# A change to a kernel

A Trainium2 kernel in raw Bass. Each change is traced through the code before it is run; then its result is given, and at the end why.

## The inputs

From the reference program:

~~~python
kernel_name = 'mk_conv_preact_d2_conv_nchw128_r2_3a5c0e'
~~~

The reference program's inputs, by name, type and shape:

~~~text
x: float32 [8, 64, 80, 80]
L0_conv_w_off: float32 [18, 64, 3, 3]
L0_conv_b_off: float32 [18]
L0_conv_w_conv: float32 [64, 64, 3, 3]
L0_conv_b_conv: float32 [64]
L1_conv_gamma: float32 [64]
L1_conv_beta: float32 [64]
L1_conv_w1: float32 [128, 64]
L1_conv_b1: float32 [128]
L1_conv_w2: float32 [64, 128]
L1_conv_b2: float32 [64]
~~~

## The kernel

This version passes the check below. Parts that the changes do not touch are left out, as marked.

~~~python
import itertools
from contextlib import ExitStack
import numpy as np
import concourse.bass as bass
from concourse import mybir
F32 = mybir.dt.float32
BF16 = mybir.dt.bfloat16
F16 = mybir.dt.float16
I32 = mybir.dt.int32
ALU = mybir.AluOpType
ACT = mybir.ActivationFunctionType
AX = mybir.AxisListType
N_IMG, C, H, W = 8, 64, 80, 80
PAIRS = N_IMG // 2
PX = H * W
P = 2 * C
TAPS = 9
GEN = 9
HID = 2 * C
WP = W + 2
HP = H + 2
BAND = 8
BANDS = H // BAND
LAST = PAIRS * BANDS
BPX = BAND * W
TILES = BPX // 128
NT = BANDS * TILES
ROWS = 4
CPX = ROWS * W
CHUNKS = H // ROWS
EPS = 1e-5
ENTRY = 2 * C
IMG_ENTRIES = W + PX
X0 = W + 1
SEG = 16
SPR = W // SEG
SLOTS = P // SEG
NSEG = H * SPR
AHEAD = 64
MAGIC = 12582912.0
STAT = 400
PIECES = 4
PIECE = PX // PIECES
PART = 4
LN_SHIFT = 2.0 ** 30
XBUFS = PAIRS
RING = 3
HALF_NT = NT // 2
ZRING = 3
_COLS = {}
_n = 0
for _name, _w in [("ident", P), ("group", P), ("selz", 12), ("grid", NT * 2), ("blk", 32), ("hash_hi", 32),
                  ("hash_lo", 32), ("tri", H), ("pair", H), ("iota", NSEG), ("place", 2 * SPR), ("one", 1),
                  ("order", SPR), ("lower", GEN * GEN)]:
    _COLS[_name] = (_n, _n + _w)
    _n += _w
N_CONST = _n
def constants():
    c = np.zeros((P, N_CONST), np.float32)
    def put(name, a):
        c[:a.shape[0], _COLS[name][0]:_COLS[name][1]] = a
    put("ident", np.eye(P))
    k = np.arange(P)
    put("group", 0.5 * (k[:, None] // 2 == k[None, :] // 2))
    sel = np.zeros((P, 3, 4))
    for j in range(4):
        for dy in range(3):
            for part in (0, C):
                sel[part + PART * (3 * j + dy):part + PART * (3 * j + dy) + 3, dy, j] = 1.0
    sel = sel.reshape(P, 12)
    put("selz", sel)
    line = np.linspace(-1.0, 1.0, H, dtype=np.float32)
    pixel = np.arange(NT)[None, :] * P + k[:, None]
    put("grid", np.stack([line[pixel // W], line[pixel % W]], -1).reshape(P, NT * 2))
    blk = np.zeros((P, 32))
    blk[k, k // C] = 1.0
    put("blk", blk)
    code = np.random.RandomState(7).randint(1, 1 << 16, C)
    for name, part in (("hash_hi", code // 256 * 256), ("hash_lo", code % 256)):
        m = np.zeros((P, 32))
        m[k, k // C] = np.tile(part, 2)
        put(name, m)
    h = np.arange(H)
    put("tri", (h[:, None] < h[None, :]) * 1.0)
    put("pair", (h[:, None] == h[None, :]) * 1.0 + (h[:, None] + 1 == h[None, :]))
    put("iota", np.tile(np.arange(NSEG), (P, 1)))
    first = h[:, None] * W + np.arange(SPR) * SEG
    put("place", np.concatenate([first, first % W], 1))
    put("one", np.ones((P, 1)))
    put("order", h[:, None] * SPR + np.arange(SPR))
    j = np.arange(GEN)
    put("lower", np.tile((j[None, :] < j[:, None]).reshape(1, -1) * 1.0, (P, 1)))
    return c
class Chain:
    def __init__(self, eng, sem):
        self.eng, self.sem, self.n = eng, sem, 0
    def link(self, ins):
        ins.then_inc(self.sem, 1)
        self.n += 1
        self.eng.wait_ge(self.sem, self.n)
A_LEAD, D_LAG = 12, 14
NORM_IN = A_LEAD + 1
NORM_X1 = BANDS + 2
STAT_SLOTS = (-17, -16, -15, -15)
MAPS = D_LAG + BANDS
FIRST_SLOT, END_SLOT = -NORM_IN - 1, BANDS * (PAIRS - 1) + MAPS + 5
SHIFTS = [3 + 3 * (b % ZRING == 0 and b > 0) + 3 * (b % ZRING == ZRING - 1) + (b == 0) + (b == BANDS - 1) for b in range(BANDS)]
ZFULL = 3000
def shifts_before(i, u):
    return sum(SHIFTS[k % BANDS] if k >= BANDS else 3 for k in range(i) if k % 2 == u)
def inside_all(i):
    return i if 0 <= i < LAST else None
def at_slot(s, offset):
    q, rest = divmod(s - offset, BANDS)
    return q if rest == 0 and 0 <= q < PAIRS else None
def program(nc, x_d, w_off_d, b_off_d, w_conv_d, b_conv_d, gamma_d, beta_d, w1_d, b1_d, w2_d, b2_d, const_d, tables, sums, kmap_d, out_d):
    with ExitStack() as ctx:
        def sb(name, shape, dt=F32):
            return ctx.enter_context(nc.sbuf_tensor(name, shape, dt))
        def sem(name):
            return ctx.enter_context(nc.semaphore(name))
        cst = sb("cst", [P, N_CONST])
        def const(name, rows=P):
            a, b = _COLS[name]
            return cst[0:rows, a:b]
        off_lhs = sb("off_lhs", [P, P])
        selz_h = sb("selz_h", [P, 12], F16)
        b_off_raw = sb("b_off_raw", [P, 2 * TAPS])
        conv_lhs = sb("conv_lhs", [P, 2, TAPS, C], F16)
        conv_scale = sb("conv_scale", [P, 4])
        ident_h = sb("ident_h", [P, P], F16)
        w1_dup = sb("w1_dup", [P, HID])
        w1_gain = sb("w1_gain", [P, 2, HID])
        w2_lhs = sb("w2_lhs", [HID, C])
        vec = sb("vec", [P, 8])
        b_conv, gamma, beta, b1, b2, b_both = (vec[:, k:k + 1] for k in range(6))
        grid_b = const("grid").rearrange("p (t o) -> p t o", o=2)
        hash_lhs = sb("hash_lhs", [P, 2, 32], BF16)
        blk_bf = sb("blk_bf", [P, 32], BF16)
        xb = [sb(f"xb{k}", [P, X0 + PX + 2 * W]) for k in range(XBUFS)]
        g_band = sb("g_band", [P, BPX])
        d_band = sb("d_band", [P, 2, BPX])
        m_band = sb("m_band", [96, BPX])
        e_band = sb("e_band", [P, 2, BPX])
        hid = sb("hid", [P, 2, 2, CPX])
        tok = sb("tok", [P, 2, TILES, 2, C])
        zband = sb("zband", [P, 2, BAND, WP], F16)
        zmoved = sb("zmoved", [P, (ZRING * BAND + 2) * W], F16)
        zeros_h = sb("zeros_h", [P, W], F16)
        zero_rows = sb("zero_rows", [W, C])
        gat = sb("gat", [P, 2, TILES, 2, 2 * ENTRY])
        idx_i = sb("idx_i", [P, NT, 2], I32)
        wgt = sb("wgt", [P, NT * 2, 4])
        wsplit = sb("wsplit", [P, TILES, 2, 2, C], F16)
        wring = sb("wring", [P, 2, RING * BAND + 2, WP], F16)
        xd = sb("xd", [P, 42, 42])
        up = sb("up", [P, BAND, 42])
        hsum = up[:].rearrange("p h w -> p (h w)")[:, 0:BAND * (W // 2)]
        s_band = sb("s_band", [P, BPX], BF16)
        q_band = sb("q_band", [P, BPX], BF16)
        raw = xb[PAIRS - 1]
        at = 0
        w_off_raw = raw[:, at:at + 2 * TAPS * TAPS]
        at += 2 * TAPS * TAPS
        conv_raw = raw[:, at:at + C * TAPS]
        at += C * TAPS
# ... lines 167 to 214 left out
        def windows(dy):
            return bass.AP(patch[:].tensor, patch[:, 0, dy, 0:1].offset,
                           [list(patch[:].ap[0]), [1, 3], [3 * (SEG + 2), SLOTS], [1, SEG]])
        def split_pixels(t):
            return t.rearrange("p j (s w) -> p j s w", s=SLOTS)
        def band_of(buf, b):
            return buf[:, X0 + b * BPX:X0 + (b + 1) * BPX]
        def chunk_of(buf, b, k):
            return buf[:, X0 + (2 * b + k) * CPX:X0 + (2 * b + k + 1) * CPX]
        ps = ctx.enter_context(nc.psum_tensor("ps", [P, 8, 512], F32))
        flat = ps[:, :, :].rearrange("p b n -> p (b n)")
        TURN, CONV, TWO, FFN, SMALL = 0, 2, 4, 6, 7
# ... lines 227 to 256 left out
        def pair_rows(q, u):
            return BANDS // 2 * (q + 1)
        @block.sync
        def _(sp):
            sp.dma_start(cst[:, :], const_d).then_inc(c_in, 16)
            def load_x(q):
                for k in range(PIECES):
                    sp.dma_start(xb[q % XBUFS][:, X0 + k * PIECE:X0 + (k + 1) * PIECE], x_d[q][:, k * PIECE:(k + 1) * PIECE])\
                      .then_inc(x_in[q % XBUFS][k], 16)
# ... lines 266 to 293 left out
            def shift_taps(i):
                b, u = i % BANDS, i % 2
                at = 1 + BAND * (b % ZRING)
                if i < BANDS:
                    sp.wait_ge(z_sb, AHEAD + i + 1)
                    for dx in range(3):
                        sp.dma_start(zfull[dx:P - 16:PART, (1 + b * BAND) * W:(1 + (b + 1) * BAND) * W].rearrange("p (h w) -> p h w", w=W),
                                     zband[dx:P - 16:PART, u, :, dx:dx + W]).then_inc(z_shift[u], 16)
                    return
                copies = [(at, 0, BAND)]
                if b % ZRING == 0 and b > 0:
                    copies.append((1 + BAND * ZRING, 0, 1))
                if b % ZRING == ZRING - 1:
                    copies.append((0, BAND - 1, 1))
                sp.wait_ge(z_sb, AHEAD + i + 1)
                sp.wait_ge(off_ps, AHEAD + (i if b == 0 else i - 1))
                for to, first, rows in copies:
                    for dx in range(3):
                        sp.dma_start(zmoved[dx:P - 16:PART, to * W:(to + rows) * W].rearrange("p (h w) -> p h w", w=W),
                                     zband[dx:P - 16:PART, u, first:first + rows, dx:dx + W]).then_inc(z_shift[u], 16)
                if b == 0:
                    sp.dma_start(zmoved[0:P - 16, 0:W], zeros_h[0:P - 16, :]).then_inc(z_shift[u], 16)
                if b == BANDS - 1:
                    sp.dma_start(zmoved[0:P - 16, (at + BAND) * W:(at + BAND + 1) * W], zeros_h[0:P - 16, :]).then_inc(z_shift[u], 16)
            def store_sums(i):
                q, b = divmod(i, BANDS)
                sp.wait_ge(m_sb, AHEAD + 2 * i + 2)
                if b == 0 and q:
                    sp.wait_ge(maps_in, 16 * 4 * q)
                for k in (2, 1, 0):
                    sp.dma_start(sums[k][:, b * BPX:(b + 1) * BPX], m_band[32 * k:32 * k + 2, :]).then_inc(m_out, 16)
            def store_y(i):
                q, b = divmod(i, BANDS)
                u = i % 2
                sp.wait_ge(y_ok, AHEAD + 2 * i + 2)
                sp.dma_start(out_d[q][:, b * BPX:(b + 1) * BPX], e_band[:, u]).then_inc(y_out[u], 16)
            def load_maps(q):
                sp.wait_ge(m_out, AHEAD + 16 * 3 * BANDS * (q + 1))
                for kind in range(3):
                    sp.dma_start(maps[:, kind], sums[kind].rearrange("i (h w) -> h i w", w=W)).then_inc(maps_in, 16)
                sp.dma_start(below[0:H - 1], sums[1][:, W:PX].rearrange("i (h w) -> h i w", w=W)).then_inc(maps_in, 16)
            def store_counts(q):
                sp.wait_ge(kmap_ok, q + 1)
                sp.dma_start(kmap_d.rearrange("(h w) i -> h (w i)", w=W), kmap_px[:].rearrange("p w i -> p (w i)")).then_inc(kmap_out, 16)
            def special(q):
                sp.wait_ge(lst_ok, q + 1)
                runs_here = sp.value_load(runs[0:1, 0:1], min_val=1, max_val=NSEG // SLOTS)
                before = sp.value_load(runs[0:1, 1:2], min_val=0, max_val=NSEG // SLOTS * PAIRS)
                sp.wait_ge(kmap_out, 16 * (q + 1))
                with sp.Fori(0, runs_here) as i:
                    for slot in range(SLOTS):
                        px = sp.value_load(lst[0:1, bass.ds(i * SLOTS + slot, 1)], min_val=0, max_val=PX - SEG)
                        if slot == 0:
                            sp.wait_ge(r_done, AHEAD + before + i)
                        sp.dma_start(counts_b[slot * SEG:(slot + 1) * SEG, :], kmap_d[bass.ds(px, SEG), :]).then_inc(counts_in, 16)
            for s in range(FIRST_SLOT, END_SLOT):
                a, m = inside_all(s + A_LEAD), inside_all(s - D_LAG)
                if s == -10:
                    load_x(1)
                if s == 0:
                    load_x(2)
                if s == BANDS // 2:
                    sp.wait_ge(ready, 3)
                    sp.wait_ge(off_ps, AHEAD + BANDS)
                    load_x(3)
                if at_slot(s, MAPS) is not None:
                    load_maps(at_slot(s, MAPS))
                if at_slot(s, MAPS + 3) is not None:
                    store_counts(at_slot(s, MAPS + 3))
                if a is not None and a % BANDS == 1 and a > BANDS:
                    shift_taps(a - 1)
                if a is not None:
                    store_tokens(a)
                if m is not None:
                    store_sums(m)
                    store_y(m)
                if a is not None and (a % BANDS > 0 or a == 0):
                    shift_taps(a)
                if at_slot(s, MAPS + 4) is not None:
                    special(at_slot(s, MAPS + 4))
        @block.gpsimd
        def _(pool):
            for counter in (d_ok, z_ps, t_ps, wtok_ok, z_sb, z_high, tok_ok, w_sb, w_ps, x1_ok, m_ps, m_sb, feat_ok, h_sb, f_ps, y_ok, e_ok,
                            r_done, conv_ps, off_ps, *tok_out, m_out, *z_shift, *y_out):
                pool.sem_inc(counter, AHEAD)
            nc.gpsimd.memset(zero_rows[:, :], 0.0).then_inc(pool_zero, 1)
            nc.gpsimd.memset(zeros_h[:, :], 0.0).then_inc(pool_zero, 1)
            nc.gpsimd.memset(zband[:], 0.0).then_inc(pool_zero, 1)
            nc.gpsimd.memset(zmoved[:, :], 0.0).then_inc(pool_zero, 1)
            nc.gpsimd.memset(zfull, 0.0).then_inc(pool_zero, 1)
            nc.gpsimd.memset(wring[:], 0.0).then_inc(pool_zero, 1)
            nc.gpsimd.memset(patch[:], 0.0).then_inc(pool_zero, 1)
            for k in range(PAIRS - 1):
                nc.gpsimd.memset(xb[k][:, 0:X0], 0.0).then_inc(pool_zero, 1)
                nc.gpsimd.memset(xb[k][:, X0 + PX:], 0.0).then_inc(pool_zero, 1)
            pool.wait_ge(table_zero, 16 * 4 * PAIRS)
            for n in range(LAST):
                q, b, u = n // BANDS, n % BANDS, n % 2
                if b == 0:
                    for k in range(2):
                        pool.wait_ge(tok_out[k], AHEAD + 16 * 4 * pair_rows(q, k))
                if b % 5 == 0:
                    pool.wait_ge(idx_ok, 2 * q + b // 5 + 1)
                pool.wait_ge(wtok_ok, AHEAD + n - 1)
                for t in range(TILES):
                    for im in range(2):
                        pool.indirect_dma_start(gat[:, u, t, im, :], None, tables[q][:, :],
                                                bass.IndirectOffsetOnAxis(ap=idx_i[:, b * TILES + t, im:im + 1], axis=0))\
                            .then_inc(gat_in[u], 16)
        @block.scalar
        def _(act):
            own = Chain(act, act_own)
            act.preload_act_table_set("natural_log_exp_and_others")
            act.wait_ge(c_in, 16)
            act.wait_ge(pool_zero, 3)
            def rsqrt_seed(src, mid, dst, given, taken, count):
                act.wait_ge(given, count)
                own.link(nc.scalar.activation(mid, src, ACT.Ln))
                nc.scalar.activation(dst, mid, ACT.Exp, scale=-0.5).then_inc(taken, 1)
# ... lines 413 to 437 left out
            def to_ring(n):
# ... lines 439 to 444 left out
                image = flat[:, TURN * 512:TURN * 512 + BPX].bitcast(F16).rearrange("p (i h w) -> p i h w", i=2, w=W)
                if n % RING == 0 and b > 0:
                    nc.scalar.activation(wring[:, :, 0, 1:1 + W], wring[:, :, RING * BAND, 1:1 + W], ACT.Copy)
                    nc.scalar.activation(wring[:, :, RING * BAND + 1, 1:1 + W], image[:, :, 0, :], ACT.Copy)
# ... lines 449 to 481 left out
            def special(q):
                x, sv = xb[q], svs[:, q % 2]
                act.wait_ge(lst_ok, q + 1)
                act.wait_ge(pool_zero, 7 + 2 * (PAIRS - 1))
                act.wait_ge(ready, 3)
                for u in range(2):
                    act.wait_ge(y_out[u], AHEAD + 16 * pair_rows(q, u))
                runs_here = act.value_load(runs[0:1, 0:1], min_val=1, max_val=NSEG // SLOTS)
                before = act.value_load(runs[0:1, 1:2], min_val=0, max_val=NSEG // SLOTS * PAIRS)
                with act.Fori(0, runs_here) as i:
                    batch = before + i
                    px = []
                    for slot in range(SLOTS):
                        px.append(act.value_load(lst[0:1, bass.ds(i * SLOTS + slot, 1)], min_val=0, max_val=PX - SEG))
                        if slot == 0:
                            act.wait_ge(r_done, AHEAD + before + i)
                        act.wait_ge(lst_ok, q + 1)
                        ins = nc.scalar.activation(patch[:, slot], x[:, bass.ds(px[slot] + X0 - W - 1, 3 * W)].rearrange(
                            "p (r w) -> p r w", w=W)[:, :, 0:SEG + 2], ACT.Identity, bias=sv[:, 8:9], scale=sv[:, 7:8])
                    ins.then_inc(r_act, 1)
                    act.wait_ge(r_dve, batch * 6 + 1)
                    for dy in range(3):
                        ins = nc.scalar.activation(split_pixels(gsq[:, 3 * dy:3 * dy + 3]), windows(dy), ACT.Square)
                    ins.then_inc(r_act, 1)
                    act.wait_ge(r_dve, batch * 6 + 3)
                    nc.scalar.activation(rn[:, 1], rn[:, 0], ACT.Ln, scale=LN_SHIFT).then_inc(ln_r, 1)
                    act.wait_ge(ln_r, batch + 1)
                    nc.scalar.activation(rn[:, 2], rn[:, 1], ACT.Exp, scale=-0.5).then_inc(r_act, 1)
                    act.wait_ge(r_dve, batch * 6 + 4)
                    nc.scalar.activation(sel[:, 0], sim[:, :, :], ACT.Exp).then_inc(r_act, 1)
                    act.wait_ge(r_pe, batch * 4 + 3)
                    for im in range(2):
                        ins = nc.scalar.activation(hid_sp[:, im, :], ps[:, im, 0:P], ACT.Relu, bias=b1)
                    ins.then_inc(r_act, 1)
                    act.wait_ge(r_done, AHEAD + batch + 1)
                    for slot in range(SLOTS):
                        act.dma_start(out_d[q][:, bass.ds(px[slot], SEG)], y_sp[:, slot * SEG:(slot + 1) * SEG]).then_inc(y_fix, 16)
            for s in range(FIRST_SLOT, END_SLOT):
                n, a, m = inside_all(s), inside_all(s + A_LEAD), inside_all(s - D_LAG)
                a1, m1 = inside_all(s + 1 + A_LEAD), inside_all(s + 1 - D_LAG)
                norm, norm_in = at_slot(s, NORM_X1), at_slot(s, -NORM_IN)
                if m is not None:
# ... lines 524 to 542 left out
                if norm is not None:
                    rsqrt_seed(sv[:, 11:12], sv[:, 5:6], sv[:, 12:13], ln_in, ln_out, 2 * norm + 2)
                if m1 is not None:
                    features(m1)
                    own_term(m1)
                if a1 is not None:
                    normalised(a1)
# ... lines 550 to 552 left out
        def _(v):
# ... lines 554 to 560 left out
            v.wait_ge(setup_dve, 4)
            def next_stats(q, first, end):
                for n in range(first, end):
                    v.wait_ge(x_in[q][(n * STAT) // PIECE], 16)
                    ins = nc.vector.bn_stats(stats_a[:, n * 6:(n + 1) * 6], xb[q][:, X0 + n * STAT:X0 + (n + 1) * STAT])
                if end == 16:
                    link(ins)
# ... lines 568 to 580 left out
            def input_norm_begin(q):
                link(nc.vector.bn_aggr(sa[:, 0:2], stats_a[:, :]))
                nc.vector.tensor_copy(sa[:, 18:20], sa[:, 0:2]).then_inc(grp_in_a, 1)
# ... lines 584 to 609 left out
            def late_setup():
                link(nc.vector.tensor_copy(ident_h[:, :], const("ident")))
                link(nc.vector.tensor_reduce(conv_scale[:, 0:1], conv_raw[:, :], AX.X, ALU.max))
                link(nc.vector.tensor_reduce(conv_scale[:, 1:2], conv_raw[:, :], AX.X, ALU.min))
                link(nc.vector.scalar_tensor_tensor(out=conv_scale[:, 0:1], in0=conv_scale[:, 1:2], scalar=-1.0, in1=conv_scale[:, 0:1],
                                                    op0=ALU.mult, op1=ALU.max))
                link(nc.vector.tensor_scalar(conv_scale[:, 2:3], conv_scale[:, 0:1], 1e-30, 1.0 / 256, ALU.max, ALU.mult))
                link(nc.vector.reciprocal(conv_scale[:, 3:4], conv_scale[:, 2:3]))
                dup = conv_dup[:, :].rearrange("p (t a c) -> p t a c", t=TAPS, a=2)
                for a in range(2):
                    ins = nc.vector.tensor_scalar(dup[:, :, a, :], conv_raw[0:C, :].rearrange("p (c t) -> p t c", t=TAPS),
                                                  conv_scale[0:C, 3:4], None, ALU.mult)
                ins.then_inc(ready, 1)
                v.wait_ge(setup_pe, 3)
                turned = flat[:, 0:TAPS * C]
                link(nc.vector.tensor_copy(conv_lhs[:, 0].rearrange("p t c -> p (t c)"), turned))
                link(nc.vector.tensor_tensor(conv_lhs[:, 1].rearrange("p t c -> p (t c)"), turned,
                                             conv_lhs[:, 0].rearrange("p t c -> p (t c)"), ALU.subtract))
                link(nc.vector.tensor_copy(w1_dup[:, :], ps[:, 3, 0:P]))
                nc.vector.memset(xb[PAIRS - 1][:, 0:X0], 0.0)
                nc.vector.memset(xb[PAIRS - 1][:, X0 + PX:], 0.0)
                nc.vector.tensor_copy(w2_lhs[:, :], ps[:, 2, 0:C]).then_inc(ready, 1)
            def low_sums(i):
                v.wait_ge(z_high, AHEAD + i + 1)
                low = zband[C:P, i % 2, :, 1:1 + W].rearrange("p (k r) w -> p k r w", k=2)
                nc.vector.tensor_tensor(low, ps[C:P, TWO:TWO + 2, 0:CPX].rearrange("p k (r w) -> p k r w", w=W), low,
                                        ALU.subtract).then_inc(z_sb, 1)
            def positions(i):
                b = i % BANDS
                t0 = b % (BANDS // 2) * TILES
                v.wait_ge(off_ps, AHEAD + i + 1)
                offs = ps[:, FFN, 0:4 * TILES].rearrange("p (t i o) -> p t i o", i=2, o=2)
                for im in range(2):
                    ins = nc.vector.scalar_tensor_tensor(
                        out=pos[:, 2 * t0:2 * (t0 + TILES), :].rearrange("p (t i) o -> p t i o", i=2)[:, :, im], in0=offs[:, :, im],
                        scalar=1.0 / TAPS, in1=grid_b[:, b * TILES:(b + 1) * TILES, :], op0=ALU.mult, op1=ALU.add)
                ins.then_inc(pos_ok, 1)
                v.wait_ge(pos_ok, i + 1)
            def indices(q, half):
                t0 = half * HALF_NT
                link(nc.vector.tensor_scalar(pos[:], pos[:], 1.0, 0.5 * (W - 1), ALU.add, ALU.mult))
                link(nc.vector.tensor_scalar(cell[:], pos[:], -0.5, 0.0, ALU.add, ALU.max))
                link(nc.vector.tensor_scalar(cell[:], cell[:], float(W - 2), MAGIC, ALU.min, ALU.add))
                link(nc.vector.tensor_scalar(cell[:], cell[:], MAGIC, None, ALU.subtract))
                link(nc.vector.tensor_tensor(tent[:, 0], pos[:], cell[:], ALU.subtract))
                link(nc.vector.tensor_scalar(tent[:, 1], tent[:, 0], 1.0, None, ALU.subtract))
                tf = tent[:].rearrange("p a t o -> p (a t o)")
                link(nc.vector.scalar_tensor_tensor(out=tf, in0=tf, scalar=-1.0, in1=tf, op0=ALU.mult, op1=ALU.min))
                link(nc.vector.tensor_scalar(tent[:], tent[:], 1.0, 0.0, ALU.add, ALU.max))
                link(nc.vector.tensor_scalar(ent[:], cell[:, :, 1], float(W), None, ALU.mult))
                link(nc.vector.tensor_tensor(ent[:], ent[:], cell[:, :, 0], ALU.add))
                for im in range(2):
                    link(nc.vector.tensor_scalar(idx_i[:, t0:t0 + HALF_NT, im], ent[:].rearrange("p (t i) -> p t i", i=2)[:, :, im],
                                                 float(im * IMG_ENTRIES + W), None, ALU.add))
                for dx in range(2):
                    for dy in range(2):
                        ins = nc.vector.tensor_tensor(wgt[:, 2 * t0:2 * (t0 + HALF_NT), 2 * dx + dy], tent[:, dx, :, 0], tent[:, dy, :, 1],
                                                      ALU.mult)
                        if dx + dy < 2:
                            link(ins)
                ins.then_inc(idx_ok, 1)
                v.wait_ge(idx_ok, 2 * q + half + 1)
            def weighted(n, half):
                u, b = n % 2, n % BANDS
                if half == 0:
                    v.wait_ge(gat_in[u], 16 * 2 * TILES * (n // 2 + 1))
                g = gat[:, u].rearrange("p t i (k c) -> p (t i k) c", c=C)[:, 4 * TILES * half:4 * TILES * (half + 1)]
                at = b * 2 * TILES + TILES * half
                wb = wgt[:, at:at + TILES, :].rearrange("p t k -> p (t k)").unsqueeze(2).broadcast_to([P, 4 * TILES, C])
                return nc.vector.tensor_tensor(g, g, wb, ALU.mult)
            def add_columns(n):
                g2 = gat[:, n % 2].rearrange("p t i (k c) -> p (t i) k c", k=2)
                return nc.vector.tensor_tensor(g2[:, :, 0, :], g2[:, :, 0, :], g2[:, :, 1, :], ALU.add)
            def add_rows(n):
                g2 = gat[:, n % 2].rearrange("p t i (k c) -> p (t i) k c", k=2)
                nc.vector.tensor_tensor(g2[:, :, 0, 0:C], g2[:, :, 0, 0:C], g2[:, :, 0, C:2 * C], ALU.add).then_inc(corners_ok, 1)
# ... lines 686 to 743 left out
            def norm_bias(q):
                v.wait_ge(gain_ps, q + 1)
                nc.vector.tensor_scalar(b1_gain[:, q % 2, :], ps[:, FFN:FFN + 2, 0], b1, None, ALU.add).then_inc(bias_ok, 1)
# ... lines 747 to 797 left out
            def marks(q):
                link(nc.vector.tensor_scalar(fl[:, 0], kmap[:], 1.0, None, ALU.is_gt))
                link(nc.vector.tensor_scalar(fl[:, 1], maps[:, 2], 1e-20, None, ALU.is_lt))
                link(nc.vector.tensor_tensor(fl[:, 0], fl[:, 0], fl[:, 1], ALU.max))
                code = maps[:, 1]
                def mark_both():
                    for a in range(2):
                        link(nc.vector.tensor_tensor(fl[:, 0, :, a:W - 1 + a], fl[:, 0, :, a:W - 1 + a], fl[:, 1, :, 0:W - 1], ALU.max))
                def mark_segments(n):
                    link(nc.vector.tensor_reduce(segi[:, n], fl[:, 0].rearrange("p i (s w) -> p i s w", w=SEG), AX.X, ALU.max))
                    return nc.vector.tensor_tensor(seg[:, n], segi[:, n, 0], segi[:, n, 1], ALU.max)
                link(nc.vector.tensor_tensor(fl[:, 1, :, 0:W - 1], code[:, :, 0:W - 1], code[:, :, 1:W], ALU.is_equal))
                mark_both()
                link(mark_segments(0))
                link(nc.vector.tensor_tensor(fl[:, 0], code, below[:], ALU.is_equal))
                for a, b in ((0, 1), (1, 0)):
                    link(nc.vector.tensor_tensor(fl[:, 1, :, 0:W - 1], code[:, :, a:W - 1 + a], below[:, :, b:W - 1 + b], ALU.is_equal))
                    mark_both()
                mark_segments(1).then_inc(sm_dve, 1)
# ... lines 817 to 835 left out
            def listed(q):
                v.wait_ge(sm_pe, 5 * q + 5)
                link(nc.vector.tensor_copy(lst_fb[:, :], ps[0:1, SMALL, 0:NSEG]))
                link(nc.vector.tensor_copy(lst[:, :], lst_fb[:, :]))
                link(nc.vector.tensor_reduce(cum[:, 1:2], ps[0:1, TWO, 0:SPR], AX.X, ALU.add))
                link(nc.vector.tensor_scalar(cum[:, 1:2], cum[:, 1:2], (SLOTS - 1) / 2, 1.0 / SLOTS, ALU.add, ALU.mult))
                link(nc.vector.tensor_scalar(cum[:, 1:2], cum[:, 1:2], MAGIC, MAGIC, ALU.add, ALU.subtract))
                link(nc.vector.tensor_scalar(cum[:, 1:2], cum[:, 1:2], 1.0, None, ALU.max))
                link(nc.vector.tensor_copy(runs[:, 0:1], cum[:, 1:2]))
                link(nc.vector.tensor_copy(runs[:, 1:2], cum[:, 0:1]))
                nc.vector.tensor_tensor(cum[:, 0:1], cum[:, 0:1], cum[:, 1:2], ALU.add).then_inc(lst_ok, 1)
                v.wait_ge(lst_ok, q + 1)
            def special(q):
# ... lines 849 to 851 left out
                with v.Fori(0, runs_here) as i:
                    batch = before + i
                    LINKS = 29
# ... lines 855 to 890 left out
                    for _ in range(2):
                        rlink(nc.vector.tensor_tensor(rn[:, 3], rn[:, 2], rn[:, 2], ALU.mult))
                        rlink(nc.vector.tensor_tensor(rn[:, 3], rn[:, 3], rn[:, 0], ALU.mult))
                        rlink(nc.vector.tensor_scalar(rn[:, 3], rn[:, 3], -0.5, 1.5, ALU.mult, ALU.add))
                        rlink(nc.vector.tensor_tensor(rn[:, 2], rn[:, 2], rn[:, 3], ALU.mult))
                    rlink(nc.vector.tensor_tensor(rn[:, 4], rn[:, 5], rn[:, 2], ALU.mult))
                    nc.vector.tensor_tensor(sim[:].rearrange("p i j -> p j i"), rn[:, 4],
                                            rn[:, 2, GEN // 2, :].unsqueeze(1).broadcast_to([P, GEN, 2]), ALU.mult).then_inc(r_dve, 1)
                    v.wait_ge(r_dve, batch * 6 + 4)
                    s_i = sim[:].unsqueeze(2).broadcast_to([P, 2, GEN, GEN])
                    s_j = sim[:].unsqueeze(3).broadcast_to([P, 2, GEN, GEN])
                    rlink(nc.vector.tensor_tensor(cmp[:, 0], s_i, s_j, ALU.is_gt))
                    rlink(nc.vector.tensor_tensor(cmp[:, 1], s_i, s_j, ALU.is_equal))
                    low = const("lower")
                    for im in range(2):
                        rlink(nc.vector.tensor_tensor(cmp[:, 1, im].rearrange("p a b -> p (a b)"),
                                                      cmp[:, 1, im].rearrange("p a b -> p (a b)"), low, ALU.mult))
                    rlink(nc.vector.tensor_tensor(cmp[:, 0], cmp[:, 0], cmp[:, 1], ALU.add))
                    rlink(nc.vector.tensor_reduce(sel[:, 1], cmp[:, 0], AX.X, ALU.add))
                    v.wait_ge(counts_in, (batch + 1) * (16 * SLOTS))
                    rlink(nc.vector.tensor_tensor(sel[:, 2], sel[:, 1],
                                                  counts_b[:, :].unsqueeze(2).broadcast_to([P, 2, GEN]), ALU.is_lt))
                    v.wait_ge(r_act, batch * 5 + 4)
                    rlink(nc.vector.tensor_tensor(sel[:, 3], sel[:, 2], sel[:, 0], ALU.mult))
                    rlink(nc.vector.tensor_reduce(dent[:, 0], sel[:, 3], AX.X, ALU.add))
                    rlink(nc.vector.tensor_scalar(dent[:, 1], dent[:, 0], 1e-8, None, ALU.add))
                    rlink(nc.vector.reciprocal(dent[:, 0], dent[:, 1]))
                    rlink(nc.vector.tensor_tensor(sel[:, 4], sel[:, 3], dent[:, 0].unsqueeze(2).broadcast_to([P, 2, GEN]), ALU.mult))
                    nc.vector.tensor_copy(wrep[:].rearrange("p j i c -> p i j c"),
                                          sel[:, 4].unsqueeze(3).broadcast_to([P, 2, GEN, C])).then_inc(r_dve, 1)
                    v.wait_ge(r_pe, batch * 4 + 2)
                    for dy, bank in enumerate((0, 1, TWO)):
                        ins = nc.vector.tensor_tensor(split_pixels(prod[:, 3 * dy:3 * dy + 3, :]),
                                                      split_pixels(ps[:, bank, 0:3 * P].rearrange("p (j w) -> p j w", w=P)), windows(dy),
                                                      ALU.mult)
                        if dy == 2:
                            rlink(ins)
                    rlink(nc.vector.tensor_reduce(agg0, prod[:].rearrange("p j w -> p w j"), AX.X, ALU.add))
                    nc.vector.tensor_tensor(agg0, agg0, agg1[:, :], ALU.add).then_inc(r_dve, 1)
                    v.wait_ge(r_dve, batch * 6 + 6)
                    for slot in range(SLOTS):
                        part = slice(slot * SEG, (slot + 1) * SEG)
                        v.wait_ge(lst_ok, q + 1)
                        ins = nc.vector.scalar_tensor_tensor(out=agg1[:, part], in0=x[:, bass.ds(starts[slot] + X0, SEG)], scalar=b_both,
                                                             in1=agg0[:, part], op0=ALU.add, op1=ALU.add)
                    rlink(ins)
                    assert k_own[0] == LINKS, k_own
                    v.wait_ge(r_pe, batch * 4 + 4)
                    nc.vector.tensor_tensor(y_sp[:, :], ps[:, TWO, 0:P], agg1[:, :], ALU.add).then_inc(r_done, 1)
                    v.wait_ge(y_fix, (batch + 1) * (16 * SLOTS))
                nc.vector.memset(done_mark[:, 0:1], 0.0).then_inc(pair_done, 1)
            next_stats(0, 0, 16)
            setup_offsets()
            for s in range(FIRST_SLOT, END_SLOT):
                n, a, m, r = inside_all(s), inside_all(s + A_LEAD), inside_all(s - D_LAG), inside_all(s - 2)
                m1, i1 = inside_all(s + 1 - D_LAG), inside_all(s + A_LEAD - 3)
                norm, norm_in = at_slot(s, NORM_X1), at_slot(s, -NORM_IN)
                if s == 0:
                    late_setup()
                if at_slot(s, MAPS + 2) is not None:
                    counts(at_slot(s, MAPS + 2))
                if at_slot(s, MAPS + 4) is not None:
                    ranked(at_slot(s, MAPS + 4))
                if n is not None:
                    link(weighted(n, 0))
                    link(weighted(n, 1))
                if i1 is not None:
                    positions(i1)
                if n is not None:
                    link(add_columns(n))
                    add_rows(n)
                if r is not None:
                    residual(r)
                if norm is not None:
                    variance(svs[:, norm % 2], SMALL, grp_out, ln_in, norm + 1)
                if norm_in is not None:
                    variance(sa, SMALL, grp_out_a, ln_in_a, norm_in + 1)
                if at_slot(s, NORM_X1 + 1) is not None:
                    norm_bias(at_slot(s, NORM_X1 + 1))
                if at_slot(s, MAPS + 1) is not None:
                    spread(at_slot(s, MAPS + 1))
                if at_slot(s, MAPS + 3) is not None:
                    chosen(at_slot(s, MAPS + 3))
                if n is not None:
                    low_part(n)
                if m is not None:
                    output(m, 0)
                if m1 is not None:
                    if m1 % BANDS == 0:
                        downsample(m1)
                    if m1 % BANDS < BANDS - 1:
                        downsample(m1 + 1)
                    difference(m1)
                if norm is not None:
                    norm_scale(norm)
                if norm_in is not None:
                    input_norm_end(norm_in)
                if a is not None:
                    low_sums(a)
                if m is not None:
                    output(m, 1)
                if r is not None:
                    measure(r)
                    if r % BANDS == BANDS - 1:
                        norm_begin(r // BANDS)
                if norm is not None:
                    norm_gain(norm)
                if at_slot(s, MAPS) is not None:
                    extremes(at_slot(s, MAPS))
                if at_slot(s, MAPS + 2) is not None:
                    marks(at_slot(s, MAPS + 2))
                for k, offset in enumerate(STAT_SLOTS):
                    if at_slot(s, offset) is not None and at_slot(s, offset) > 0:
                        next_stats(at_slot(s, offset), 4 * k, 4 * k + 4)
                if at_slot(s, -NORM_IN - 1) is not None:
                    input_norm_begin(at_slot(s, -NORM_IN - 1))
                if i1 is not None and i1 % 5 == 4:
                    indices(i1 // BANDS, i1 % BANDS // 5)
                if at_slot(s, MAPS + 4) is not None:
                    listed(at_slot(s, MAPS + 4))
                    special(at_slot(s, MAPS + 4))
        @block.tensor
        def _(pe):
            pe.wait_ge(c_in, 16)
            ident = const("ident")
            pe.wait_ge(ready, 1)
            read = {TURN: None, TWO: None, FFN: None, SMALL: None}
            def take(bank):
                if read[bank]:
                    pe.wait_ge(*read[bank])
            def late_setup():
                pe.wait_ge(ready, 2)
                take(TURN)
                for t in range(TAPS):
                    ins = nc.tensor.transpose(ps[:, t // 8, (t % 8) * C:(t % 8 + 1) * C], conv_dup[:, t * P:(t + 1) * P],
                                              const("ident", C)[:, 0:C])
                ins.then_inc(setup_pe, 1)
                nc.tensor.transpose(ps[:, 3, 0:P], w1_raw[:, :, :].rearrange("p a c -> p (a c)"), ident).then_inc(setup_pe, 1)
                nc.tensor.transpose(ps[:, 2, 0:C], w2_raw[:, :], const("ident", C)[:, 0:C]).then_inc(setup_pe, 1)
                pe.wait_ge(ready, 3)
            def group_mean(t, taken, given, count, seen, seen_count):
                pe.wait_ge(taken, count)
                take(SMALL)
                nc.tensor.matmul(ps[:, SMALL, 0:2], const("group"), t[:, 18:20], start=True, stop=True).then_inc(given, 1)
                read[SMALL] = (seen, seen_count)
            def gain_bias(q):
                sv = svs[:, q % 2]
                pe.wait_ge(norm_b, q + 1)
                take(FFN)
                take(SMALL)
                for im in range(2):
                    a = slice(im * C, (im + 1) * C)
                    ins = nc.tensor.matmul(ps[:, FFN + im, 0:1], w1_dup[a, :], sv[a, 16:17], start=True, stop=True)
                ins.then_inc(gain_ps, 1)
                read[FFN] = read[SMALL] = (bias_ok, q + 1)
            def partial_sums(i):
                pe.wait_ge(g_ok, i + 1)
                take(TWO)
                for k in range(2):
                    ins = nc.tensor.matmul(ps[:, TWO + k, 0:CPX], off_lhs[:, :], g_band[:, k * CPX:(k + 1) * CPX],
                                           start=True, stop=True)
                ins.then_inc(z_ps, 1)
                read[TWO] = (z_sb, AHEAD + i + 1)
            def tokens(i):
                pe.wait_ge(g_ok, i + 1)
                take(TURN)
                for t in range(TILES):
                    ins = nc.tensor.transpose(ps[:, TURN + t // 4, (t % 4) * P:(t % 4 + 1) * P], g_band[:, t * P:(t + 1) * P], ident)
                ins.then_inc(t_ps, 1)
                read[TURN] = (tok_ok, AHEAD + i + 1)
            def offsets(i):
                b = i % BANDS
                for u in range(2):
                    pe.wait_ge(z_shift[u], AHEAD + 16 * shifts_before(i + 1 if b == BANDS - 1 else i + 2, u))
                take(FFN)
                moved, top = (zfull, b * BAND) if i < BANDS else (zmoved, b % ZRING * BAND)
                for n in range(TILES):
                    for dy in range(3):
                        at = (top + dy) * W + n * P
                        ins = nc.tensor.matmul(ps[:, FFN, 4 * n:4 * n + 4], moved[:, at:at + P], selz_h[:, 4 * dy:4 * dy + 4],
                                               start=(dy == 0), stop=(dy == 2))
                ins.then_inc(off_ps, 1)
                read[FFN] = (pos_ok, i + 1)
# ... lines 1074 to 1083 left out
            def convolve(n, k):
                b = n % BANDS
                first = 1 + BAND * (n % RING) + k * ROWS
                if k == 1 and b < BANDS - 1:
                    pe.wait_ge(w_sb, AHEAD + n + 2)
                else:
                    pe.wait_ge(w_sb, AHEAD + n + 1)
                if k == 0:
                    pe.wait_ge(x1_ok, AHEAD + n)
                order = (4, 0, 1, 2, 3, 5, 6, 7, 8)
                for a in range(2):
                    for t in order:
                        dy, dx = t // 3, t % 3
                        lo = 1 if b == 0 and k == 0 and dy == 0 else 0
                        hi = ROWS - 1 if b == BANDS - 1 and k == 1 and dy == 2 else ROWS
                        for im in range(2):
                            ins = nc.tensor.matmul(ps[im * C:(im + 1) * C, CONV + k, lo * W:hi * W], conv_lhs[:, a, t, :],
                                                   wring[:, im, first - 1 + dy + lo:first - 1 + dy + hi, dx:dx + W],
                                                   start=(a == 0 and t == order[0]), stop=(a == 1 and t == order[-1]))
                ins.then_inc(conv_ps, 1)
            def hidden(i, k):
# ... lines 1105 to 1113 left out
            def second(i, k):
                pe.wait_ge(h_sb, AHEAD + 2 * i + k + 1)
                take(FFN)
                for im in range(2):
                    ins = nc.tensor.matmul(ps[im * C:(im + 1) * C, FFN, 0:CPX], w2_lhs[:, :], hid[:, k, im, :], start=True, stop=True)
                ins.then_inc(f_ps, 1)
                read[FFN] = (y_ok, AHEAD + 2 * i + k + 1)
# ... lines 1121 to 1130 left out
            def small_step(q, step):
                pe.wait_ge(sm_dve, 5 * q + step)
                take(SMALL)
                if step == 1:
                    nc.tensor.transpose(ps[0:4, SMALL, 0:H], mm[:, 0:4], const("ident", H)[:, 0:H]).then_inc(sm_pe, 1)
                    read[SMALL] = (sm_dve, 5 * q + 2)
                elif step == 2:
                    nc.tensor.matmul(ps[0:H, SMALL, 0:4], const("one", 4).broadcast_to([4, H]), diag[:, 0:4], start=True, stop=True).then_inc(sm_pe, 1)
                    read[SMALL] = (kmap_ok, q + 1)
                elif step == 3:
                    nc.tensor.matmul(ps[0:H, SMALL, 0:SPR], const("ident", H)[:, 0:H], seg[:, 0], start=True, stop=False)
                    nc.tensor.matmul(ps[0:H, SMALL, 0:SPR], const("pair", H), seg[:, 1], start=False, stop=True).then_inc(sm_pe, 1)
                    read[SMALL] = (sm_dve, 5 * q + 4)
                elif step == 4:
                    nc.tensor.matmul(ps[0:H, SMALL, 0:SPR], const("tri", H), seg[:, 2], start=True, stop=True)
                    nc.tensor.matmul(ps[0:H, SMALL, SPR:2 * SPR], const("one", H).broadcast_to([H, H]), seg[:, 2],
                                     start=True, stop=True).then_inc(sm_pe, 1)
                    read[SMALL] = (sm_dve, 5 * q + 5)
                elif step == 5:
                    take(TWO)
                    for part, bank in ((0, SMALL), (1, TWO + 1)):
                        for n in range(SPR):
                            nc.tensor.matmul(ps[:, bank, 0:NSEG], place[:, part, n:n + 1].broadcast_to([H, P]), hot[:, n, :],
                                             start=(n == 0), stop=(n == SPR - 1))
                    nc.tensor.matmul(ps[0:1, TWO, 0:SPR], const("one", H), seg[:, 2], start=True, stop=True).then_inc(sm_pe, 1)
            def special(q):
                take(TURN)
                take(FFN)
                pe.wait_ge(lst_ok, q + 1)
                runs_here = pe.value_load(runs[0:1, 0:1], min_val=1, max_val=NSEG // SLOTS)
                before = pe.value_load(runs[0:1, 1:2], min_val=0, max_val=NSEG // SLOTS * PAIRS)
                with pe.Fori(0, runs_here) as i:
                    batch = before + i
                    pe.wait_ge(r_act, batch * 5 + 2)
                    pe.wait_ge(r_dve, batch * 6 + 2)
                    pe.wait_ge(lst_ok, q + 1)
                    for j in range(GEN):
                        nc.tensor.matmul(ps[:, FFN, 2 * j:2 * j + 2], prod[:, j, :], const("blk")[:, 0:2], start=True, stop=True)
                    for j in range(GEN):
                        ins = nc.tensor.matmul(ps[:, FFN, 2 * GEN + 2 * j:2 * GEN + 2 * j + 2], gsq[:, j, :],
                                               const("blk")[:, 0:2], start=True, stop=True)
                    ins.then_inc(r_pe, 1)
                    pe.wait_ge(r_dve, batch * 6 + 5)
                    pe.wait_ge(lst_ok, q + 1)
                    for j in range(GEN):
                        ins = nc.tensor.matmul(ps[:, (0, 1, TWO)[j // 3], (j % 3) * P:(j % 3 + 1) * P],
                                               wrep[:, j].rearrange("p i c -> p (i c)"), ident, start=True, stop=True)
                    ins.then_inc(r_pe, 1)
                    pe.wait_ge(r_dve, batch * 6 + 6)
                    pe.wait_ge(lst_ok, q + 1)
                    for im in range(2):
                        a = slice(im * C, (im + 1) * C)
                        ins = nc.tensor.matmul(ps[:, im, 0:P], w1_dup[a, :], agg0[a, :], start=True, stop=True)
                    ins.then_inc(r_pe, 1)
                    pe.wait_ge(r_act, batch * 5 + 5)
                    pe.wait_ge(lst_ok, q + 1)
                    for im in range(2):
                        ins = nc.tensor.matmul(ps[im * C:(im + 1) * C, TWO, 0:P], w2_lhs[:, :], hid_sp[:, im, :], start=True, stop=True)
                    ins.then_inc(r_pe, 1)
                    pe.wait_ge(r_done, AHEAD + batch + 1)
            for s in range(FIRST_SLOT, END_SLOT):
                n, c1, c0 = inside_all(s), inside_all(s - 2), inside_all(s - 1)
                a, m, i = inside_all(s + A_LEAD), inside_all(s - D_LAG), inside_all(s + A_LEAD - 2)
                norm, norm_in = at_slot(s, NORM_X1), at_slot(s, -NORM_IN)
                if s == 0:
                    late_setup()
                if m is not None:
                    hidden(m, 0)
                if m is not None:
                    pixel_sums(m, 0)
                if c1 is not None:
                    convolve(c1, 1)
                if norm is not None:
                    group_mean(svs[:, norm % 2], grp_in, grp_out, norm + 1, ln_in, 2 * norm + 1)
                if norm_in is not None:
                    group_mean(sa, grp_in_a, grp_out_a, norm_in + 1, ln_in_a, norm_in + 1)
                if at_slot(s, NORM_X1 + 1) is not None:
                    gain_bias(at_slot(s, NORM_X1 + 1))
                if at_slot(s, MAPS + 1) is not None:
                    small_step(at_slot(s, MAPS + 1), 1)
                if at_slot(s, MAPS + 3) is not None:
                    small_step(at_slot(s, MAPS + 3), 3)
                if m is not None:
                    hidden(m, 1)
                    second(m, 0)
                if a is not None:
                    tokens(a)
                if m is not None:
                    pixel_sums(m, 1)
                if a is not None:
                    partial_sums(a)
                if n is not None:
                    turn_back(n)
                if m is not None:
                    second(m, 1)
                if c0 is not None:
                    convolve(c0, 0)
                if i is not None and at_slot(s, MAPS + 4) is None:
                    offsets(i)
                if at_slot(s, MAPS + 1) is not None:
                    small_step(at_slot(s, MAPS + 1), 2)
                if at_slot(s, MAPS + 3) is not None:
                    small_step(at_slot(s, MAPS + 3), 4)
                if at_slot(s, MAPS + 4) is not None:
                    small_step(at_slot(s, MAPS + 4), 5)
                    special(at_slot(s, MAPS + 4))
                    if i is not None:
                        offsets(i)
_INS = ["x", "L0_conv_w_off", "L0_conv_b_off", "L0_conv_w_conv", "L0_conv_b_conv", "L1_conv_gamma", "L1_conv_beta",
        "L1_conv_w1", "L1_conv_b1", "L1_conv_w2", "L1_conv_b2"]
def kernel(**inputs):
    import concourse.bacc as bacc
    from concourse.bass_utils import run_bass_kernel_spmd as run
    nc = bacc.Bacc("TRN2", target_bir_lowering=False, num_devices=1)
    arrays, args = {}, []
    for name in _INS:
        a = np.ascontiguousarray(inputs[name])
        if name == "x":
            a = a.reshape(PAIRS, P, PX)
        arrays[name] = a
        args.append(nc.dram_tensor(name, a.shape, F32, kind="ExternalInput").ap())
    arrays["consts"] = constants()
    args.append(nc.dram_tensor("consts", (P, N_CONST), F32, kind="ExternalInput").ap())
    args.append([nc.dram_tensor(f"table{q}", (2 * IMG_ENTRIES, ENTRY), F32).ap() for q in range(PAIRS)])
    args.append(nc.dram_tensor("sums", (3, 2, PX), F32).ap())
    args.append(nc.dram_tensor("kmap_d", (PX, 2), F32).ap())
    out = nc.dram_tensor("y", (PAIRS, P, PX), F32, kind="ExternalOutput").ap()
    program(nc, *args, out)
    r = run(nc, [arrays], core_ids=[0])
    return r.results[0]["y"].reshape(N_IMG, C, H, W)
~~~

## The check

Each version is built for the chip and then run in the instruction-level simulator with its race detector on. The run must end, and the outputs must be finite and agree with the reference within bounds. A version can fail by a data race, a semaphore race, a deadlock, NaN or inf, wrong values, a read of memory that it has not written, or a refusal by the build. The simulator fills memory that was never written with NaN and refuses most reads of bytes that still belong to an earlier tile.

## Change 1, to the kernel above

~~~diff
--- before.py
+++ after.py
@@ -102,12 +102,17 @@
 NORM_IN = A_LEAD + 1
 NORM_X1 = BANDS + 2
 STAT_SLOTS = (-17, -16, -15, -15)
+FIRST_STATS = -4
 MAPS = D_LAG + BANDS
 FIRST_SLOT, END_SLOT = -NORM_IN - 1, BANDS * (PAIRS - 1) + MAPS + 5
 SHIFTS = [3 + 3 * (b % ZRING == 0 and b > 0) + 3 * (b % ZRING == ZRING - 1) + (b == 0) + (b == BANDS - 1) for b in range(BANDS)]
 ZFULL = 3000
 def shifts_before(i, u):
     return sum(SHIFTS[k % BANDS] if k >= BANDS else 3 for k in range(i) if k % 2 == u)
+def offset_bands(s):
+    early = {-2: (6, 7), -1: (8, 9)}.get(s, (s + A_LEAD - 4,) if 0 <= s + A_LEAD - 4 < 6 else ())
+    i = s + A_LEAD - 2
+    return early + ((i,) if BANDS <= i < LAST else ())
 def inside_all(i):
     return i if 0 <= i < LAST else None
 def at_slot(s, offset):
@@ -348,7 +353,7 @@
                         sp.dma_start(counts_b[slot * SEG:(slot + 1) * SEG, :], kmap_d[bass.ds(px, SEG), :]).then_inc(counts_in, 16)
             for s in range(FIRST_SLOT, END_SLOT):
                 a, m = inside_all(s + A_LEAD), inside_all(s - D_LAG)
-                if s == -10:
+                if s == -7:
                     load_x(1)
                 if s == 0:
                     load_x(2)
@@ -943,8 +948,10 @@
             setup_offsets()
             for s in range(FIRST_SLOT, END_SLOT):
                 n, a, m, r = inside_all(s), inside_all(s + A_LEAD), inside_all(s - D_LAG), inside_all(s - 2)
-                m1, i1 = inside_all(s + 1 - D_LAG), inside_all(s + A_LEAD - 3)
+                m1 = inside_all(s + 1 - D_LAG)
                 norm, norm_in = at_slot(s, NORM_X1), at_slot(s, -NORM_IN)
+                for i in offset_bands(s - 1):
+                    positions(i)
                 if s == 0:
                     late_setup()
                 if at_slot(s, MAPS + 2) is not None:
@@ -954,8 +961,6 @@
                 if n is not None:
                     link(weighted(n, 0))
                     link(weighted(n, 1))
-                if i1 is not None:
-                    positions(i1)
                 if n is not None:
                     link(add_columns(n))
                     add_rows(n)
@@ -1000,12 +1005,15 @@
                 if at_slot(s, MAPS + 2) is not None:
                     marks(at_slot(s, MAPS + 2))
                 for k, offset in enumerate(STAT_SLOTS):
-                    if at_slot(s, offset) is not None and at_slot(s, offset) > 0:
+                    if at_slot(s, offset) is not None and at_slot(s, offset) > 1:
                         next_stats(at_slot(s, offset), 4 * k, 4 * k + 4)
+                if s == FIRST_STATS:
+                    next_stats(1, 0, 16)
                 if at_slot(s, -NORM_IN - 1) is not None:
                     input_norm_begin(at_slot(s, -NORM_IN - 1))
-                if i1 is not None and i1 % 5 == 4:
-                    indices(i1 // BANDS, i1 % BANDS // 5)
+                for i in offset_bands(s - 1):
+                    if i % 5 == 4:
+                        indices(i // BANDS, i % BANDS // 5)
                 if at_slot(s, MAPS + 4) is not None:
                     listed(at_slot(s, MAPS + 4))
                     special(at_slot(s, MAPS + 4))
@@ -1190,7 +1198,7 @@
                     pe.wait_ge(r_done, AHEAD + batch + 1)
             for s in range(FIRST_SLOT, END_SLOT):
                 n, c1, c0 = inside_all(s), inside_all(s - 2), inside_all(s - 1)
-                a, m, i = inside_all(s + A_LEAD), inside_all(s - D_LAG), inside_all(s + A_LEAD - 2)
+                a, m = inside_all(s + A_LEAD), inside_all(s - D_LAG)
                 norm, norm_in = at_slot(s, NORM_X1), at_slot(s, -NORM_IN)
                 if s == 0:
                     late_setup()
@@ -1225,8 +1233,9 @@
                     second(m, 1)
                 if c0 is not None:
                     convolve(c0, 0)
-                if i is not None and at_slot(s, MAPS + 4) is None:
-                    offsets(i)
+                if at_slot(s, MAPS + 4) is None:
+                    for i in offset_bands(s):
+                        offsets(i)
                 if at_slot(s, MAPS + 1) is not None:
                     small_step(at_slot(s, MAPS + 1), 2)
                 if at_slot(s, MAPS + 3) is not None:
@@ -1234,7 +1243,7 @@
                 if at_slot(s, MAPS + 4) is not None:
                     small_step(at_slot(s, MAPS + 4), 5)
                     special(at_slot(s, MAPS + 4))
-                    if i is not None:
+                    for i in offset_bands(s):
                         offsets(i)
 _INS = ["x", "L0_conv_w_off", "L0_conv_b_off", "L0_conv_w_conv", "L0_conv_b_conv", "L1_conv_gamma", "L1_conv_beta",
         "L1_conv_w1", "L1_conv_b1", "L1_conv_w2", "L1_conv_b2"]
~~~

### Trace

1. The diff, hunk by hunk.
 - Constants: `FIRST_STATS = -4` and `offset_bands(s)`, which lists the bands whose `offsets` PE issues in slot s.
 - SP: `load_x(1)` moves from slot -10 to -7 (`xb[1]`, `x_in[1][0..3]`).
 - DVE, loop head: `i1` goes. `positions(i)` for `offset_bands(s - 1)` now opens the slot, ahead of `late_setup`, `counts`, `ranked` and `weighted` (bank FFN, `pos`, `off_ps`, `pos_ok`).
 - DVE, after `weighted`: the old `positions(i1)` call is removed.
 - DVE, stats: pair 1 leaves `STAT_SLOTS`, and `next_stats(1, 0, 16)` runs in slot -4. `indices` follows the new list.
 - PE: `offsets` is looped over `offset_bands(s)`, both in ordinary slots and after `special`.

2. Band coverage. `s + A_LEAD - 4` is s+8, so bands 0..5 fall in slots -8..-3. The dictionary gives (6, 7) at -2 and (8, 9) at -1. The tail i = s+10 begins with band 10 at slot 0 and ends with 39 at slot 29. At s = -2 the tail would be 8, and `BANDS <= i` rejects it. Every band appears once and in ascending order, so `pos_ok` and `off_ps` still count in band order. Previously band i ran in slot i-10. Bands 0..5 are now two slots later, 6 and 8 are later by two and one, 7 by one, and 9 and 10 onward are unmoved.

3. Do two `offsets` in one slot overwrite bank FFN or deadlock? In PE slot -2, `offsets(6)` sets `read[FFN] = (pos_ok, 7)`, and `offsets(7)` calls `take(FFN)`. `positions(6)` is at the head of DVE slot -1, so PE in slot -2 waits on DVE's next slot. To reach it DVE must finish slot -2, whose printed late wait is `low_sums(10)` on `z_high`. That follows `partial_sums(10)`, which PE issues in slot -2 before `offsets`. DVE therefore reaches `positions(6)`, `pos_ok` becomes 7, and `offsets(7)` runs and feeds `positions(7)`. Slot -1 is alike: `offsets(9)` needs `pos_ok >= 9` from `positions(8)` at the head of DVE slot 0, and after `positions(6)` and `positions(7)`, fed by PE's slot -2, DVE slot -1 needs only `partial_sums(11)`, issued earlier. The wait also keeps PE's write to FFN off DVE's read.

4. Slot 0 and `late_setup`. DVE's `late_setup` waits `setup_pe` 3, which PE reaches only after `offsets(9)`. Had `positions(8)` stayed after it, the two would lock. It now precedes it: `for i in offset_bands(s - 1): positions(i)` comes before `if s == 0`. `offsets(10)` then waits `pos_ok` 10 from `positions(9)`, also in that head. No cycle.

5. `positions` at the head of later slots: does DVE now wait for PE work that needs DVE's same slot? `positions(i)` in slot s needs PE's `offsets` at the end of slot s-1. Before it, PE runs `second(m,1)`, then `convolve(c0,0)` with `x1_ok` AHEAD+(s-2), meaning residuals through s-3, done in DVE slot s-1. FFN's last reader is `output(m,1)` of DVE slot s-1. In a special slot, PE's `offsets` follows `special`, which pairs with DVE's `special` at the end of s-1. Everything needed lies in DVE slots up to s-1. `output`, `residual` and `turn_back` bodies are left out; their calls sit in the same slots as before.

6. `pos` reuse. `positions(4)` and `indices(0,0)` are in DVE slot -3; `positions(5)`, which rewrites the first columns of `pos`, is at the head of -2. `indices` ends with `v.wait_ge(idx_ok, ...)`, so its reads are over. `indices(0,1)` is at the end of slot 0 and `positions(10)` opens slot 1. Pool's gather 0 gets `idx_ok` 1 from slot -3, before `weighted(0)` at slot 0. Gather 5 needs `idx_ok` 2 from slot 0, before `weighted(5)`.

7. `z_shift`, the serious question. `offsets(0)` waits for `z_shift[0]` and `z_shift[1]` at AHEAD+48. With the delay, SP has reached bands 2, 3 and perhaps 4, whose DMAs increment the same two semaphores, and `shift_taps` for i < BANDS waits only on `z_sb`. The Trainium skill's DMA page warns that two DMAs in flight on one semaphore can satisfy a wait before the first has landed. Formerly PE's `offsets(i-1)` in slot i-11 awaited band i before `partial_sums(i+2)` in slot i-10, hence before band i+2 was issued. That chain is gone for the early bands. Can band 2's increments mix with band 0's?

8. Band 2 cannot be issued until `z_sb` AHEAD+3, after ACT's high half and `low_sums(2)` have rewritten `zband[:, 0]`, which band 0's DMAs read. So something must hold that rewrite until the reads finish. Even before the change PE's chain could not do this for band 2: no `offsets(-1)` exists, and `offsets(0)` followed `partial_sums(2)` within slot -10. `low_sums` prints only the `z_high` wait. An overwrite of `zband[:, 0]` under a running DMA would be a data race in a version known to be clean, so the ordering must come from a completion wait elsewhere, in ACT's left-out `partial_sums` or on the path to it. The diff touches no left-out line there. Such a wait makes band i complete before band i+2 is issued on the same parity, so the 48th increment on each semaphore can only come from bands 0 and 1. It is deduced and not read; this is the residual risk.

9. Destination of the shifted rows. Bands 0..9 go to distinct rows of `zfull`, so delayed reading meets no overwriting by later bands. `load_x(3)`, slot 5, waits `off_ps` AHEAD+BANDS, so `xb[3]` is filled only after `offsets(9)`. For i = 10 and 11, `shift_taps` waits `off_ps` AHEAD+10, delivered in PE slot -1. SP stalls there until DVE reaches `positions(8)`. PE's `offsets(8)` and `offsets(9)` need shifts through band 9, issued by SP in slot -3, so SP's stall does not feed back. `store_tokens` is left out; its band 11 call follows that stall as before.

10. Stats of pair 1. `load_x(1)` in SP slot -7 precedes any wait tied to DVE slot -4. `next_stats(1, 0, 16)` waits each `x_in[1][k]` at 16: n = 0..15 gives k = 0..3, four pieces of 1600, each with four 400-wide reads. `end == 16` links the last one, and `input_norm_begin(1)` follows in slot -4 in code order. PE's `group_mean` and DVE's `variance` stay in slot -3. `stats_a` was last read by pair 0's linked `bn_aggr` in slot -14. Pairs 2 and 3 keep the old slots through `> 1`.

11. Weighing. Issue counts, FFN turn-taking, `pos` reuse, the slot 0 handshake and the stats order all close on printed lines. The riskiest access is the delayed read of `zfull` under `pe.wait_ge(z_shift[u], ...)`. It closes on the `zband` parity ordering deduced in step 8, while distinct `zfull` rows exclude overwriting. No printed line yields a cycle or an unordered pair, so the forecast is a pass, with a semaphore race as the main alternative.

Verdict before the run: it passes the check (chance of passing: 84 in 100).

### Result

The version passed the check.

## Why change 1 passed

A near version deadlocked:

~~~text
DeadlockException: Deadlock detected!
simulate(): machine quiescent with 43 timeline(s) still parked — deadlock:
  core 0 I-10844: parked on SemWait { wait: SyncWait { sync_type: semaphore, id: 149, ant_name: Some("pos_ok"), wait_mode: sem_ge_imm, wait_value: Some(9), wait_reg: None }, receive_overhead_ns: 29 }
  core 0 I-1704: parked on SemWait { wait: SyncWait { sync_type: semaphore, id: 155, ant_name: Some("wtok_ok"), wait_mode: sem_ge_imm, wait_value: Some(65), wait_reg: None }, 
~~~

From that version to this one:

~~~diff
--- before.py
+++ after.py
@@ -951,4 +951,6 @@
                 m1 = inside_all(s + 1 - D_LAG)
                 norm, norm_in = at_slot(s, NORM_X1), at_slot(s, -NORM_IN)
+                for i in offset_bands(s - 1):
+                    positions(i)
                 if s == 0:
                     late_setup()
@@ -960,6 +962,4 @@
                     link(weighted(n, 0))
                     link(weighted(n, 1))
-                for i in offset_bands(s - 1):
-                    positions(i)
                 if n is not None:
                     link(add_columns(n))
~~~

The easiest place to break is the start of slot 0. `offset_bands(-1)` is `(8, 9)`, so PE issues two `offsets` in slot -1. `offsets(8)` sets `read[FFN] = (pos_ok, 9)`, and `take(FFN)` in `offsets(9)` waits for it. Only DVE's `positions(8)` raises `pos_ok` to 9, in DVE's slot 0. DVE's `late_setup`, also in slot 0, stops at `v.wait_ge(setup_pe, 3)`. PE gives those increments in its own `late_setup`, after `offsets(9)` in its program.

In this version `for i in offset_bands(s - 1): positions(i)` stands before `if s == 0`, so `positions(8)` runs first and PE goes on. The near version had the loop after `weighted`, behind `late_setup`. DVE then waited for PE's setup while PE waited for `positions(8)`.

The message fits: I-10844 is parked on `pos_ok` 9, very likely PE in `offsets(9)`. The `wtok_ok` 65 wait is likely Pool at n = 2 (AHEAD + 1), downstream of the stall.

The deciding rule comes from the code: each engine's program waits in order, so a wait must not precede the increment that its partner needs first. Before the change, PE's slot -1 held `offsets(9)` alone and its `pos_ok` 9 came from DVE's slot -1, ahead of `late_setup`.

On a chip. No chip run of this version is shown, and a pass in the simulator leaves that open.

The trace in hindsight. The forecast was right. Step 4 decided it: it names the lock that the near version hit, `positions(8)` behind `late_setup`, and the line order that avoids it; step 3 sets out the `pos_ok` handshake behind it. Step 8 rested on a deduction about ACT's left-out `partial_sums`. Step 5 leaned on left-out bodies of `output`, `residual` and `turn_back`, and step 9 on the unprinted placement of `zfull` in `xb[3]`. The pass settles, for the simulator, that the `z_shift` increments of step 7 raise no reported race and that the later pair 1 statistics arrive in time. It does not show which left-out line orders the rewrite of `zband`.

To carry over. When work is delayed so that one engine issues two items in a slot through one PSUM bank, find where the other engine frees the bank between them, and check that no one-time handshake between the two engines stands ahead of that release.
